# A change to a kernel

A Trainium2 kernel in raw Bass. Each change is traced through the code before it is run; then its result is given, and at the end why.

## The inputs

From the reference program:

~~~python
kernel_name = 'mk_gnn_preln_d4_gnn_r32_34ef06'
~~~

The reference program's inputs, by name, type and shape:

~~~text
x: float32 [3125, 256]
src: int32 [53125]
dst: int32 [53125]
edge_attr_4: float32 [53125, 4]
edge_attr_64: float32 [53125, 64]
L0_gnn_gamma: float32 [256]
L0_gnn_beta: float32 [256]
L0_gnn_W1: float32 [256, 256]
L0_gnn_a_src1: float32 [4, 64]
L0_gnn_a_dst1: float32 [4, 64]
L0_gnn_b1: float32 [256]
L0_gnn_W2: float32 [256, 256]
L0_gnn_a_src2: float32 [8, 32]
L0_gnn_a_dst2: float32 [8, 32]
L0_gnn_b2: float32 [256]
L0_gnn_Wu: float32 [512, 256]
L0_gnn_bu: float32 [256]
L1_gnn_mlp_w: float32 [5, 512, 256]
L1_gnn_mlp_b: float32 [5, 256]
L1_gnn_ew1: float32 [5, 1, 128]
L1_gnn_ew2: float32 [5, 3, 128]
L1_gnn_bn_g: float32 [5, 256]
L1_gnn_bn_b: float32 [5, 256]
L2_gnn_W: float32 [256, 256]
L2_gnn_b: float32 [256]
L3_gnn_W1: float32 [256, 576]
L3_gnn_b1: float32 [256]
L3_gnn_W2: float32 [256, 256]
L3_gnn_b2: float32 [256]
L3_gnn_W_ih: float32 [768, 256]
L3_gnn_b_ih: float32 [768]
L3_gnn_W_hh: float32 [768, 256]
L3_gnn_b_hh: float32 [768]
~~~

## The kernel

This version passes the check below. Parts that the changes do not touch are left out, as marked.

~~~python
from contextlib import ExitStack
import numpy as np
import concourse.bass as bass
from concourse import mybir
F32 = mybir.dt.float32
F16 = mybir.dt.float16
BF16 = mybir.dt.bfloat16
I32 = mybir.dt.int32
U32 = mybir.dt.uint32
ALU = mybir.AluOpType
ACT = mybir.ActivationFunctionType
AX = mybir.AxisListType
# ... lines 13 to 107 left out
def program(nc, a, out):
    top = ExitStack()
    with top:
# ... lines 111 to 122 left out
        def is_first(j):
            return isinstance(j, int) and j == 0
# ... lines 125 to 136 left out
        ident_bf = sb("ident_bf", [P, P], BF16)
# ... lines 138 to 166 left out
        mask = sb("mask", [P, 2, 2 * P], BF16, early)
# ... lines 168 to 192 left out
        with ExitStack() as ctx:
# ... lines 194 to 207 left out
            with nc.Block() as block:
# ... lines 209 to 229 left out
                def _(dve):
# ... lines 231 to 239 left out
                    o.did(nc.vector.tensor_scalar(ident_bf[:], iota_row[:], pidx[:, 0:1], None, ALU.is_equal))
# ... lines 241 to 261 left out
                def _(pe):
                    pe.wait_ge(hist_zero, 1)
                    pe.nop().then_inc(hots_used, 2)
                    with pe.Fori(0, HJ // HB) as b:
                        pe.wait_ge(hots_ready, b + 1)
                        for j in range(HB):
                            last = nc.tensor.matmul(
                                hist[:], lo_hot[:, bass.ds(b % 2, 1), j, :].rearrange("p o n -> p (o n)"),
                                hi_hot[:, bass.ds(b % 2, 1), j, :].rearrange("p o n -> p (o n)"),
                                start=False, stop=True, skip_group_check=True)
# ... lines 272 to 344 left out
        with ExitStack() as ctx:
# ... lines 346 to 400 left out
            with nc.Block() as block:
# ... lines 402 to 475 left out
                def _(dve):
# ... lines 477 to 525 left out
                    o.did(nc.vector.memset(mask[:, 0, P:], 1.0))
                    o.did(nc.vector.memset(mask[:, 1, 0:P], LATE))
                    o.did(TS(mask[:, 0, 0:P], lower[:], LATE - 1.0, 1.0, ALU.mult, ALU.add))
                    o.did(TS(mask[:, 1, P:], lower[:], LATE - 1.0, 1.0, ALU.mult, ALU.add))
# ... lines 530 to 557 left out
                    for c in range(PRE):
                        if c >= 4:
                            o.need(n - 3)
                        n = o.did(nc.vector.scalar_tensor_tensor(
                            pre_same[:, c % 4, :], pre_rep[:, c // 4, c % 4 // 2 * (2 * P):(c % 4 // 2 + 1) * (2 * P)], key_raw[:, c:c + 1],
                            mask[:, c % 2, :], ALU.is_equal, ALU.mult, accum_out=number_pre[:, c:c + 1]))
# ... lines 564 to 612 left out
        with ExitStack() as ctx:
# ... lines 614 to 682 left out
            with nc.Block() as block:
# ... lines 684 to 694 left out
                def _(pe):
                    def turn(t):
                        pe.wait_ge(z_ready, t + 1)
                        if t >= 2:
                            pe.wait_ge(zT_sb, t - 1)
                        for k in range(2):
                            m = nc.tensor.transpose(p_zT[t % 2][:, k, :], zs[:, t % 2, k * P:(k + 1) * P], ident[:])
                        m.then_inc(zT_ps, 1)
                    turn(0)
                    for t in range(NT):
                        if t + 1 < NT:
                            turn(t + 1)
# ... lines 707 to 757 left out
        def within(j, ahead):
            return not isinstance(j, int) or j + ahead < GROUPS
        with ExitStack() as ctx:
# ... lines 761 to 763 left out
            with ExitStack() as inner:
# ... lines 765 to 790 left out
                p_out = [ps(f"p_out{q}", [P, 2, 512], F32, inner) for q in range(2)]
                rows_in = [sem(f"a_rows_in{r}") for r in range(4)]
                rep_in = [sem(f"a_rep_in{q}") for q in range(2)]
                (idx_ready, scores_ready, turned_in, run_ready, run_turned, rhs_ready, hot_ready, away_ready, tops, fall_ready, hi_ready,
                 scale_ready, hotT_ready, tab_ready, arg_ready, weight_ready, msg_ready, sums_ready, added, place_ready,
                 keys_used, apart_ready, g_order) = (sem("a_" + x) for x in (
                     "idx_ready", "scores_ready", "turned_in", "run_ready", "run_turned", "rhs_ready", "hot_ready", "away_ready", "tops",
                     "fall_ready", "hi_ready", "scale_ready", "hotT_ready", "tab_ready", "arg_ready", "weight_ready", "msg_ready",
                     "sums_ready", "added", "place_ready", "keys_used", "apart_ready", "order"))
# ... lines 800 to 803 left out
                with nc.Block() as block:
                    @block.sync
                    def _(sp):
                        def work(g, k, i):
                            q = k % 2
                            first, n = PARTS[k]
                            if not (isinstance(g, int) and g < 2):
# ... lines 811 to 824 left out
                    def _(act):
                        def indices(g, r):
                            nc.scalar.copy(idx[r][:], src_step[:, bass.ds(g * U, U)]).then_inc(idx_ready, 1)
                        def take_scores(g, r, i):
                            act.wait_ge(rows_in[r], i * 64 + 64)
                            if not (isinstance(g, int) and g == 0):
                                act.wait_ge(turned_in, g)
                            nc.scalar.copy(scores[:].rearrange("p (u h) -> p u h", u=U), slots(r)).then_inc(scores_ready, 1)
                        def edge_hot(g, r):
                            if not (isinstance(g, int) and g < 4):
                                act.wait_ge(sums_ready, g - 3)
                            if not (isinstance(g, int) and g == 0):
# ... lines 837 to 854 left out
                        def work(j, k, i):
                            act.wait_ge(arg_ready, j + 1)
                            nc.scalar.activation(slots(k), zz[:], ACT.Exp).then_inc(weight_ready, 1)
                            if within(j, 2):
                                take_scores(j + 2, *after(k, i, 2))
                            if within(j, 1):
                                r, n = after(k, i, 1)
                                node_hot(j + 1, r % 2, n * 2 + r // 2)
                            if within(j, 2):
                                edge_hot(j + 2, (k + 2) % 4)
                            if within(j, 4):
                                indices(j + 4, k)
                            if within(j, 1):
                                rescale(j + 1, (k + 1) % 2)
                            if isinstance(j, int) and j == 3:
# ... lines 870 to 882 left out
                    @block.gpsimd
                    def _(pool):
                        def gather(r, u):
                            nc.gpsimd.indirect_dma_start(
                                rows[r][:, u, :], None, att_dram,
                                bass.IndirectOffsetOnAxis(ap=idx[r][:, u:u + 1].bitcast(U32), axis=0)).then_inc(rows_in[r], 16)
                        def pair(r, n, before):
                            pool.wait_ge(placed, before * 16)
                            pool.nop().then_inc(waits_passed, 1)
                            for c in range(2):
                                nc.gpsimd.indirect_dma_start(
                                    count_dram, bass.IndirectOffsetOnAxis(ap=place[r][:, n, c:c + 1].bitcast(U32), axis=0),
                                    number[r][:, 2 * n + c:2 * n + c + 1], None, compute_op=ALU.add).then_inc(placed, 16)
                        def work(j, k, i, late):
                            ahead = within(j, 3)
                            r, before = (k + 3) % 4, issued(k, i, late)
                            second = k == 0 or (k == 2 and not late)
                            pool.wait_ge(place_ready, j + 1)
                            if k % 2 == 0:
                                pair(k, 0, before)
                            if ahead:
                                pool.wait_ge(idx_ready, j + 4)
                                if not is_first(j):
                                    pool.wait_ge(sums_ready, j)
                                pool.nop().then_inc(waits_passed, 1)
                                gather(r, 0)
                                if k % 2 == 0:
                                    gather(r, 1)
                            if second:
                                pair(k, 1, before + 2)
                            elif k % 2 == 1:
                                pair(k, 0, before)
                                if ahead:
                                    gather(r, 1)
                            if ahead:
                                gather(r, 2)
                                gather(r, 3)
                        for g in range(3):
                            pool.wait_ge(idx_ready, g + 1)
                            for u in range(U):
                                gather(g, u)
                        rounds_in_two(pool, work)
                        scatter_late(pool, 0, LATE_ATT)
                        pool.wait_ge(blank_out, 16)
                    @block.tensor
                    def _(pe):
                        def turn(g):
                            pe.wait_ge(scores_ready, g + 1)
                            if not is_first(g):
                                pe.wait_ge(run_ready, g)
                            pe.nop().then_inc(waits_passed, 1)
                            nc.tensor.transpose(p_in[:], scores[:], ident[:]).then_inc(turned_in, 1)
                        def turn_back(g):
                            pe.wait_ge(run_ready, g + 1)
                            if not is_first(g):
                                pe.wait_ge(rhs_ready, g)
                            nc.tensor.matmul(p_run[:].rearrange("p u h -> p (u h)"), run[:], ident[0:U * HW, 0:U * HW],
                                             start=True, stop=True).then_inc(run_turned, 1)
                        def node_tops(g, r):
                            pe.wait_ge(rhs_ready, g + 1)
                            pe.wait_ge(hot_ready, g + 1)
                            if not is_first(g):
                                pe.wait_ge(hi_ready, g)
                            for u in range(U):
                                m = nc.tensor.matmul(p_top[:, u, :], hot[r][:, u, :], rhs[:, u, :], start=True, stop=True)
                            m.then_inc(tops, 1)
                        def look_up(g, tile):
                            pe.wait_ge(hotT_ready, g + 1)
                            pe.wait_ge(hi_ready, g + 1)
                            if not is_first(g):
                                pe.wait_ge(arg_ready, g)
                            for u in range(U):
                                m = nc.tensor.matmul(p_tab[:, u, :], hotT[:, u, :],
                                                     tab[:, bass.ds(tile, 1), :].rearrange("p o h -> p (o h)"), start=True, stop=True)
                            m.then_inc(tab_ready, 1)
                        def add_up(j, k, u):
                            q = k % 2
                            pe.wait_ge(msg_ready, j * U + u + 1)
                            for side in range(2):
                                m = nc.tensor.matmul(p_out[q][:, side, 0:HALF], hot[k][:, u, :], rows[k][:, u, side * HALF:(side + 1) * HALF],
# ... lines 963 to 979 stand in the diff
                            for k in range(4):
                                work(i * 4 + k, k, tiles)
                        turn(0)
                        turn_back(0)
                        node_tops(0, 0)
                        look_up(0, read_registers(nc, group_table, 0, 1, ET.PE, NT - 1)[0])
                        body(0, False)
                        with pe.Fori(1, GROUPS // 4 - 1) as i:
                            body(i, False)
                        body(GROUPS // 4 - 1, True)
                    @block.vector
                    def _(dve):
                        o = Order(dve, g_order)
                        TT, TS, STT = nc.vector.tensor_tensor, nc.vector.tensor_scalar, nc.vector.scalar_tensor_tensor
                        lo, hi = tab[:, :, 0:HW], tab[:, :, HW:]
                        own_slots = acc[:, :, 0:SUMS].rearrange("p t (h c) -> p t h c", h=HW)[:, :, :, HEAD - 1]
                        o.link(TT(hi, own_slots, lo, ALU.add))
                        o.did(nc.vector.memset(own_slots, 1.0))
                        o.did(nc.vector.memset(acc[:, :, SUMS:], 0.0))
                        o.link(STT(hi, hi, 0.2, hi, ALU.mult, ALU.max))
                        def flat(ap):
                            return ap.rearrange("p o s -> p (o s)")
                        def over(ap, n):
                            return ap.unsqueeze(2).broadcast_to([P, HW, n])
                        def run_up(g, q, i):
                            dve.wait_ge(rep_in[q], i * 96 + 96)
                            dve.wait_ge(turned_in, g + 1)
                            nc.vector.tensor_tensor_scan(run[:], pen[q][:], p_in[:], -BIG, ALU.add, ALU.max).then_inc(run_ready, 1)
                        def run_ends(g):
                            grp = bass.ds(g * U, U)
                            dve.wait_ge(run_turned, g + 1)
                            TS(rhs[:, :, HW], last_step[:, grp], PRESENT, None, ALU.mult)
                            TT(rhs[:, :, 0:HW], p_run[:], last_step[:, grp].unsqueeze(2).broadcast_to([P, U, HW]), ALU.mult).then_inc(rhs_ready, 1)
                        def no_edge(g):
                            dve.wait_ge(tops, g + 1)
                            return TS(absent[:], p_top[:, :, HW], -PRESENT, None, ALU.add)
                        def node_max():
                            return TT(found[:], p_top[:, :, 0:HW], absent[:].unsqueeze(2).broadcast_to([P, U, HW]), ALU.add)
                        def group_max():
                            return nc.vector.tensor_reduce(best[:], found[:].rearrange("p u h -> p h u"), AX.X, ALU.max)
                        def with_own(tile):
                            return TT(best[:], best[:], flat(tab[:, bass.ds(tile, 1), 0:HW]), ALU.add)
                        def bent():
                            return STT(best[:], best[:], 0.2, best[:], ALU.mult, ALU.max)
                        def top_of(tile):
                            return TT(best[:], best[:], flat(tab[:, bass.ds(tile, 1), HW:]), ALU.max)
                        def falls(g, q, tile):
                            TT(fall[q][:], flat(tab[:, bass.ds(tile, 1), HW:]), best[:], ALU.subtract).then_inc(fall_ready, 1)
                        def new_top(g, tile):
                            dve.wait_ge(fall_ready, g + 1)
                            TT(flat(tab[:, bass.ds(tile, 1), HW:]), best[:], best[:], ALU.max).then_inc(hi_ready, 1)
                        def alike(g, k, i, n, late):
                            first, count = PARTS[k]
                            if n == 0 and not (isinstance(g, int) and g < 4):
                                before = PRE + (-6, -4, -2, 0)[k]
                                dve.wait_ge(placed, i * ((BODY - 2) * 16) + before * 16 if late else
                                            i * (BODY * 16) + (before - 2 * LATE_ROUNDS) * 16)
                            one = STT(same[:, n, :], key_rep[k % 2][:, n // 2 * 2:n // 2 * 2 + 2, :].rearrange("p u e -> p (u e)"),
                                      column(key_raw, i * BODY + (PRE + first + n)), mask[:, n % 2, :], ALU.is_equal, ALU.mult,
                                      accum_out=number[k][:, n:n + 1])
                            if n == count - 1:
                                one.then_inc(keys_used, 1)
                        def if_first(g, k, i):
                            first, n = PARTS[k]
                            dve.wait_ge(keys_used, g + 1)
                            return STT(place_f[:, 0:n // 2, :].rearrange("p n c -> p (n c)"), number[k][:, 0:n], 0.0,
                                       key_off[:, bass.ds(i * (BODY // 2) + (PRE + first) // 2, n // 2), :].rearrange("p n c -> p (n c)"),
                                       ALU.is_gt, ALU.mult)
                        def at_place(k, i, late):
                            n = 1 if late and k == 2 else PARTS[k][1] // 2
                            TT(place[k][:, 0:n, :], place_f[:, 0:n, :], own_place[:].unsqueeze(1).broadcast_to([P, n, 2]),
                               ALU.add).then_inc(place_ready, 1)
                            if late and k == 2:
                                TT(place_late[:, bass.ds(i, 1), :], place_f[:, 1:2, :], own_place[:].unsqueeze(1), ALU.add).then_inc(late_made, 1)
                                nc.vector.tensor_copy(number_late[:, bass.ds(i * 2, 2)], number[2][:, 2:4]).then_inc(late_made, 1)
                        def edge_places(k, i):
                            if k == 0:
                                return TS(own_tile[:], src_tile[:], column(iota_row, i), None, ALU.is_equal)
                            if k == 1:
                                return nc.vector.tensor_tensor_scan(run_place[:], own_tile[:], own_tile[:], column(offset, i), ALU.add, ALU.max)
# ... lines 1060 to 1066 left out
                        def scale_sums(j, q, tile):
                            dve.wait_ge(sums_ready, j + 1)
                            dve.wait_ge(scale_ready, j + 1)
                            if not is_first(j):
                                dve.wait_ge(added, j)
                            own = heads(flat(acc[:, bass.ds(tile, 1), 0:SUMS]))
                            return o.did(TT(own, own, over(scale[q][:], HEAD), ALU.mult))
                        def add_sums(j, q, tile):
                            own = flat(acc[:, bass.ds(tile, 1), :]).rearrange("p (s n) -> p s n", s=2)
                            TT(own, own, p_out[q][:, :, 0:HALF], ALU.add).then_inc(added, 1)
                        def work(j, k, i, tile_before, tile_after, late=False):
                            o.enter(j)
                            q, k1, i1 = k % 2, (k + 1) % 4, i + (k + 1) // 4
                            before, ahead = not is_first(j), within(j, 1)
# ... lines 1081 to 1164 left out
                        dve.wait_ge(added, GROUPS)
# ... lines 1166 to 1590 left out
        with ExitStack() as ctx:
# ... lines 1592 to 1619 left out
            with nc.Block() as block:
# ... lines 1621 to 1629 left out
                def _(pe):
                    def turn(t):
                        if t >= 2:
                            pe.wait_ge(taken, t - 1)
                        pe.wait_ge(applied, t + 1)
                        for m in range(2):
                            k = nc.tensor.transpose(p_turn[t % 2][:, m, :], hx[:, t, m * P:(m + 1) * P], ident[:])
                        k.then_inc(turned, 1)
                    turn(0)
                    pe.wait_ge(g_in, 32)
                    for t in range(NT):
                        if t + 1 < NT:
                            turn(t + 1)
# ... lines 1643 to 1749 left out
        with ExitStack() as ctx:
# ... lines 1751 to 1757 left out
            with ExitStack() as inner:
                row_parts = sb("row_parts", [P, NT, 3, D], BF16, inner)
                attr_w = sb("attr_w", [P, D], F32, inner)
                with ExitStack() as inmost:
# ... lines 1762 to 1770 left out
                    with nc.Block() as block:
# ... lines 1772 to 1787 left out
                        def _(pe):
                            def turn(t):
                                if t >= 2:
                                    pe.wait_ge(taken, t - 1)
                                pe.wait_ge(applied, t + 1)
                                for m in range(2):
                                    k = nc.tensor.transpose(p_turn[t % 2][:, m, :], h3[:, t, m * P:(m + 1) * P], ident[:])
                                k.then_inc(turned, 1)
                            turn(0)
                            pe.wait_ge(m_in, 64)
                            for t in range(NT):
                                if t + 1 < NT:
                                    turn(t + 1)
# ... lines 1801 to 1856 left out
                (idx_ready, turn_hot_ready, sum_hot_ready, hotT_ps, attrT_ps, turned_sb, pre_done, pre_added, msg_ready, sums_ready,
                 added, local_ready) = (sem("e_" + x) for x in (
                     "idx_ready", "turn_hot_ready", "sum_hot_ready", "hotT_ps", "attrT_ps", "turned_sb", "pre_done", "pre_added", "msg_ready",
                     "sums_ready", "added", "local_ready"))
# ... lines 1861 to 1868 left out
                with nc.Block() as block:
# ... lines 1870 to 1902 left out
                    def _(pe):
                        pe.nop().then_inc(attrT_ps, 2)
                        def turn(g, q, slot, n):
                            pe.wait_ge(attrs_ready, g + 3)
                            pe.wait_ge(turned_sb, g)
                            for v in range(2):
                                r = nc.tensor.transpose(p_attrT[:, v, :], attrs[q][:, 2 * v:2 * v + 2, :].rearrange("p u c -> p (u c)"), ident[:])
                            r.then_inc(attrT_ps, 1)
                            pe.wait_ge(turn_hot_ready, g + 1)
                            for u in range(4):
                                r = nc.tensor.transpose(p_hotT[:, u, :], turn_hot[q][:, u, :], ident_bf[:])
                            r.then_inc(hotT_ps, 1)
                        def products(g, q, i, tiles):
                            pe.wait_ge(turned_sb, g + 1)
                            pe.wait_ge(pre_added, g + 1)
                            for v in range(2):
                                for half in range(2):
                                    own = slice(half * ED, (half + 1) * ED)
                                    nc.tensor.matmul(p_pre[q][:, half, v, :], attrT[q][own, v, :], attr_w[own, :],
                                                     start=(v == 0), stop=False, skip_group_check=True)
                            for u in range(4):
                                for n in range(3):
                                    r = nc.tensor.matmul(p_pre[q][:, u % 2, u // 2, :], hotT[q][:, u, :],
                                                         row_parts[:, bass.ds(tiles[u], 1), n, :].rearrange("p o d -> p (o d)"),
                                                         start=False, stop=(u >= 2 and n == 2), skip_group_check=True)
                            r.then_inc(pre_done, 1)
                        def add_up(g, q):
                            pe.wait_ge(msg_ready, g + 1)
                            pe.wait_ge(sum_hot_ready, g + 1)
                            for v in range(2):
                                pe.wait_ge(added, g * 4 + 2 * v + 2)
# ... lines 1934 to 1936 left out
                        def pair_of(i, slot, n):
                            tiles = read_registers(nc, by_src_table, i * 8 + 4, 8, ET.PE, NT - 1)
                            products(i * 2 + 1, 1, i, tiles[0:4])
                            turn(i * 2 + 2, 0, slot, n)
                            add_up(i * 2, 0)
                            products(i * 2 + 2, 0, i + 1, tiles[4:8])
                            turn(i * 2 + 3, 1, slot + 1, n)
                            add_up(i * 2 + 1, 1)
                        turn(0, 0, 0, 0)
                        products(0, 0, 0, read_registers(nc, by_src_table, 0, 4, ET.PE, NT - 1))
                        turn(1, 1, 1, 0)
# ... lines 1948 to 1952 left out
                    def _(act):
                        act.nop().then_inc(idx_ready, 2)
                        act.nop().then_inc(attrs_ready, 2)
                        def pack(g, q, slot, n):
                            act.wait_ge(group_in[slot], n * 16 + 16)
                            if not (isinstance(g, int) and g < 2):
# ... lines 1959 to 1974 left out
                        def widen_hot(g, q):
                            act.wait_ge(turn_hot_ready, g + 1)
                            if not (isinstance(g, int) and g < 2):
# ... lines 1978 to 1998 left out
                    def _(dve):
                        TT, TS = nc.vector.tensor_tensor, nc.vector.tensor_scalar
                        dve.nop().then_inc(pre_added, 2)
                        dve.nop().then_inc(added, 4)
# ... lines 2003 to 2024 left out
                        def add_sums(g, q, tiles):
                            for u in range(4):
                                if u % 2 == 0:
                                    dve.wait_ge(sums_ready, g * 2 + u // 2 + 1)
                                dve.wait_ge(added, g * 4 + u + 4)
                                own = agg_sum[:, bass.ds(tiles[u], 1), :].rearrange("p o d -> p (o d)")
                                TT(own, own, p_sum[u // 2][:, u % 2, :], ALU.add).then_inc(added, 1)
# ... lines 2032 to 2047 left out
                        dve.wait_ge(added, SL + 4)
# ... lines 2049 to 2073 left out
            with nc.Block() as block:
# ... lines 2075 to 2094 left out
                def _(pe):
                    def turn(t, q):
                        pe.wait_ge(agg_ready, t + 1)
                        for m in range(2):
                            r = nc.tensor.transpose(p_t[q][:, m, :], agg[q][:, m * P:(m + 1) * P], ident[:])
                        r.then_inc(turns, 1)
                    turn(0, 0)
                    pe.wait_ge(u_in, 80)
                    def work(t, q, i):
                        if not (isinstance(t, int) and t == NT - 1):
                            pe.wait_ge(copies, t + 1)
                            turn(t + 1, 1 - q)
# ... lines 2107 to 2121 left out
                def _(act):
# ... lines 2123 to 2129 left out
                    def work(t, q, i):
                        left = NT - t if isinstance(t, int) else NT
# ... lines 2132 to 2144 left out
                def _(dve):
# ... lines 2146 to 2151 left out
                    def work(t, q, i):
                        o.enter(t)
                        left = NT - t if isinstance(t, int) else NT
# ... lines 2155 to 2214 left out
~~~

## The check

Each version is built for the chip and then run in the instruction-level simulator with its race detector on. The run must end, and the outputs must be finite and agree with the reference within bounds. A version can fail by a data race, a semaphore race, a deadlock, NaN or inf, wrong values, a read of memory that it has not written, or a refusal by the build. The simulator fills memory that was never written with NaN and refuses most reads of bytes that still belong to an earlier tile.

## Change 1, to the kernel above

~~~diff
--- before.py
+++ after.py
@@ -963,17 +963,27 @@
                                                      start=(u == 0), stop=(u == U - 1))
                             if u == U - 1:
                                 m.then_inc(sums_ready, 1)
+                        def keep_clock(k, n):
+                            for i in range(n):
+                                nc.tensor.matmul(p_out[k % 2][:, i % 2, 272:], ident_bf[:], mask[:, 1, 0:240], start=False, stop=True,
+                                                 skip_group_check=True)
                         def work(j, k, tiles):
-                            if within(j, 1):
-                                turn(j + 1)
-                                turn_back(j + 1)
-                                node_tops(j + 1, (k + 1) % 4)
                             if not (isinstance(j, int) and j < 2):
                                 pe.wait_ge(added, j - 1)
+                            if within(j, 1):
+                                keep_clock(k, 3)
+                                turn(j + 1)
+                                keep_clock(k, 3)
+                                turn_back(j + 1)
+                                keep_clock(k, 3)
+                                node_tops(j + 1, (k + 1) % 4)
                             for u in range(U - 1):
+                                keep_clock(k, 3)
                                 add_up(j, k, u)
                             if within(j, 1):
+                                keep_clock(k, 3)
                                 look_up(j + 1, tiles[k])
+                            keep_clock(k, 3)
                             add_up(j, k, U - 1)
                         def body(i, last):
                             tiles = read_registers(nc, group_table, i * 4 + 1, 3 if last else 4, ET.PE, NT - 1)
~~~

### Trace

1. The diff has one hunk, in the attention block's PE stream.
 - `keep_clock(k, n)` is new: n matmuls into `p_out[k % 2][:, i % 2, 272:]`, stationary `ident_bf[:]`, moving `mask[:, 1, 0:240]`, `start=False, stop=True`, no increment.
 - The `added >= j - 1` wait moves from after `node_tops` to the top of `work`.
 - `keep_clock(k, 3)` goes before `turn`, `turn_back`, `node_tops`, every `add_up` and `look_up`.

2. Operands. `ident_bf` is BF16 [128,128]. `mask` is BF16 [128,2,256], so `mask[:, 1, 0:240]` is [128,240]. `p_out[q]` is F32 [128,2,512], and columns 272 to 511 number 240. The shapes match, the output is fp32 in PSUM, and each matmul stays inside one 2 KiB bank. No allocation is added.

3. Who wrote the sources? `ident_bf` comes from `tensor_scalar(ident_bf[:], iota_row[:], ...)` in the first block. In row 1 of `mask`, `memset(mask[:, 1, 0:P], LATE)` fills 0..127 and `TS(mask[:, 1, P:], ...)` fills 128..255, in an earlier block. Is `mask` still live? `alike` reads `mask[:, n % 2, :]` on the DVE in this same block, so it is, and the printed code here only reads it. Two readers of `mask` do not conflict.

4. Can a filler hit a bank that the DVE is reading? `add_sums(j, q, ...)` reads `p_out[q][:, :, 0:HALF]`, the same two banks but other columns; the Trainium skill's PSUM page says disjoint columns still collide. Since j = 4i + k, `k % 2` is j's parity.
 - j=0 uses pair 0 and j=1 pair 1, with no earlier reader in this block.
 - j=2 waits `added >= 1`, so `add_sums(0)` has finished with pair 0.
 - j=9 waits 8, which is `add_sums(7)`; the last j waits GROUPS-2.
 From j=2 on, every filler now follows this wait. Had the wait kept its old place, the first nine would have preceded it.

5. The other end: does a filler run after `sums_ready`? The last `keep_clock` precedes `add_up(j, k, U - 1)`, whose final matmul increments `sums_ready`. The TensorE page says matmuls complete in program order, so the fillers have landed by then. Those of `work(j+1)` use the other pair. This collision question closes.

6. Do fillers damage the sum? `add_up` with u=0 has `start=True` on each side and clears that whole bank's bits. Fillers have `start=False`, so they clear nothing; they set bits only on columns 272 onward. Columns 0..HALF-1 keep their bits, and u=1..U-1 add as before. The definition of HALF is left out; overlap would need HALF above 272. Two 512-column banks suggest that a row exceeds 512 columns, so HALF is somewhat over 256; 272 is consistent with a bound just above it, though the printed lines do not prove it.

7. What do the first fillers add onto? In j=0 and j=1, twelve fillers run before the first `start=True`. Clear bits mean overwrite; set bits mean adding to leftovers from an earlier phase. The printed readers of `p_out` stop at HALF, so neither result reaches an output. After u=0, the bits are clear and the next filler overwrites with finite mask values. An accumulate onto unwritten PSUM would need a set bit without a write; with bits followed from writes this is a small remaining risk. The group check is skipped for the fillers.

8. Does the earlier wait close a cycle? PE `work(j)` now needs `add_sums(j-2)` before `turn(j+1)`. The DVE body is left out, but its `tile_before` and `before = not is_first(j)` point to `add_sums(j-1)` in DVE `work(j)`, so `add_sums(j-2)` sits in DVE `work(j-1)`. There, `ahead = within(j, 1)` reaches group j only: `run_up(j)` needs `turned_in` j+1, from PE `work(j-1)`. `scale_sums(j-2)` needs `sums_ready` j-1, from PE `work(j-2)`. At j=2: `added` 1 needs `sums_ready` 1, from PE `work(0)`. ACT's `take_scores(j+1)` in its `work(j-1)` needs `turned_in` j+1, also already issued. No printed edge points back into PE `work(j)`.

9. Counts: fillers increment nothing, and the `waits_passed` nop in `turn` still runs once per call, so no semaphore total changes.

10. Forecast: no certain fault stands. The riskiest access is the filler into a bank read by `add_sums`, closed by the moved `added` wait and by `sums_ready` on the last `add_up`. The residue is the hidden DVE order and HALF.

Verdict before the run: it passes the check (chance of passing: 80 in 100).

### Result

The version read memory that it had not written, or went out of bounds.

~~~text
RuntimeError: Attempt to read data for psum tensor p_out1 (id: 21) accessed memory that's potentially conflicting with
  - turned3 (line 114, 
~~~

## Trying a fix

Step 7 names the leftovers that `start=False` adds onto. The message (cut after `turned3`, line 114) shows them in `p_out1`, hence likely at `work(1)`, before `add_up` clears bits. The opening call needs `start=True`, for both pairs; later calls after u=0 must not clear the running sum.

~~~diff
--- before.py
+++ after.py
@@ -964,7 +964,7 @@
                             if u == U - 1:
                                 m.then_inc(sums_ready, 1)
-                        def keep_clock(k, n):
+                        def keep_clock(k, n, fresh=False):
                             for i in range(n):
-                                nc.tensor.matmul(p_out[k % 2][:, i % 2, 272:], ident_bf[:], mask[:, 1, 0:240], start=False, stop=True,
+                                nc.tensor.matmul(p_out[k % 2][:, i % 2, 272:], ident_bf[:], mask[:, 1, 0:240], start=fresh, stop=True,
                                                  skip_group_check=True)
                         def work(j, k, tiles):
@@ -972,5 +972,5 @@
                                 pe.wait_ge(added, j - 1)
                             if within(j, 1):
-                                keep_clock(k, 3)
+                                keep_clock(k, 3, True)
                                 turn(j + 1)
                                 keep_clock(k, 3)
~~~

The first three fillers of each `work` with a successor overwrite columns 272 to 511 of both banks, so later ones add only onto values of `p_out`. Clearing bits there is harmless: `added` has passed and `add_up` at u=0 clears them again. Fillers between the `add_up` calls keep `start=False`, so sums survive. No count or space changes. HALF above 272, or a hidden wait order, could still show a second fault. Chance of passing: 86 in 100.

The patched version passed the check.

The pass confirms that `start=True` on the opening fillers of each `work` with a successor cures the reported read, though no chip ran it. No filler, wait or overlap is given up. "`added` has passed" is false for j=0 and j=1, which skip that wait; no earlier sum exists there. The last `work` skips the opening call; its fillers rely on columns that earlier groups wrote. That the reported read arose in `work(1)` remains a likely reading, since the message is cut short.

## Why change 1 failed

The PSUM page of the Trainium skill decides it: a matmul without `first_mm` adds where `has_written` is set, and the bits belong to physical PSUM, so they outlast the tensor that set them. Before the change, `add_up` at u=0 opened each bank with `start=True` and wrote every column that its later matmuls added to.

On a chip the same page predicts a silent add to the leftovers where the bits are set. The sums stay out of reach if `HALF` is at most 272.

The trace in hindsight. Step 7 reached the place and dismissed it, because "The printed readers of `p_out` stop at HALF". That weighs only outputs, while the check also refuses the read itself.

The same step's "An accumulate onto unwritten PSUM would need a set bit without a write" misses the deciding case: a matmul through an earlier tensor on the same bank can have set the bit, although nothing has yet been written there under the new name.

Step 10 then left step 7's "small remaining risk" out of its residue. Steps 4 and 5, on the `added` waits and on `sums_ready`, hold.

To carry over. When matmuls use `start=False` on PSUM columns that nothing has written under that tensor's name, and no `start=True` matmul has cleared the bits of that bank on those partitions since its previous owner, treat each as a possible read of the bank's previous owner, even if nothing later reads the result.
